# A change to a kernel

A Trainium2 kernel in Tile. Each change is traced through the code before it is run; then its result is given, and at the end why.

## The inputs

From the reference program:

~~~python
kernel_name = 'mk_seq_preln_d4_jaxref_r8_f404c4'
~~~

The reference program's inputs, by name, type and shape:

~~~text
L0_attn_x: float32 [8, 512, 128]
L0_attn_Wq: float32 [128, 128]
L0_attn_gq: float32 [128]
L0_attn_bq: float32 [128]
L0_attn_Wk: float32 [128, 128]
L0_attn_gk: float32 [128]
L0_attn_bk: float32 [128]
L0_attn_Wv: float32 [128, 128]
L0_attn_gv: float32 [128]
L0_attn_bv: float32 [128]
L0_attn_Wp: float32 [128, 128]
L0_attn_bp: float32 [128]
L0_ffn_Wm: float32 [128, 128]
L0_ffn_bm: float32 [128]
L0_ffn_expert_emb: float32 [16, 16]
L0_ffn_W1: float32 [16, 16, 64]
L0_ffn_b1: float32 [16, 64]
L0_ffn_W2: float32 [16, 64, 16]
L0_ffn_b2: float32 [16, 16]
L0_ffn_Wo: float32 [128, 128]
L0_ffn_bo: float32 [128]
L1_attn_w_qkv: float32 [384, 128]
L1_attn_w_out: float32 [128, 128]
L1_ffn_index_b: int32 [256]
L1_ffn_index_t: int32 [256]
L1_ffn_sw1: float32 [64, 128]
L1_ffn_sb1: float32 [64]
L1_ffn_sw2: float32 [64, 128]
L1_ffn_sb2: float32 [64]
L1_ffn_sw3: float32 [128, 64]
L1_ffn_sb3: float32 [128]
L1_ffn_s_ln_g: float32 [64]
L1_ffn_s_ln_b: float32 [64]
L1_ffn_sg_w: float32 [1, 128]
L1_ffn_sg_b: float32 [1]
L1_ffn_eg_w: float32 [8, 128]
L1_ffn_eg_b: float32 [8]
L1_ffn_exp_bias: float32 [8]
L1_ffn_ew1: float32 [8, 64, 128]
L1_ffn_eb1: float32 [8, 64]
L1_ffn_ew2: float32 [8, 64, 128]
L1_ffn_eb2: float32 [8, 64]
L1_ffn_ew3: float32 [8, 128, 64]
L1_ffn_eb3: float32 [8, 128]
L1_ffn_sel_ln_g: float32 [64]
L1_ffn_sel_ln_b: float32 [64]
L2_attn_q_w: float32 [16, 64, 128]
L2_attn_q_b: float32 [16, 1, 64]
L2_attn_k_w: float32 [16, 64, 128]
L2_attn_k_b: float32 [16, 1, 64]
L2_attn_v_w: float32 [16, 64, 128]
L2_attn_v_b: float32 [16, 1, 64]
L2_attn_l_w: float32 [128, 1024]
L2_attn_l_b: float32 [1, 128]
L2_ffn_expert_weights: float32 [1024, 2]
L2_ffn_expert_indices: int32 [1024, 2]
L2_ffn_w1_A: float32 [512, 128]
L2_ffn_w1_B: float32 [512, 512]
L2_ffn_w2_A: float32 [512, 512]
L2_ffn_w2_B: float32 [512, 128]
L3_attn_W1: float32 [128, 128]
L3_attn_W2: float32 [128, 128]
L3_attn_bias: float32 [128]
L3_attn_embeddings_table: float32 [21, 128]
L3_ffn_w_gate: float32 [352, 128]
L3_ffn_w_up: float32 [352, 128]
L3_ffn_w_down: float32 [128, 352]
~~~

## The kernel

This version passes the check below. Parts that the changes do not touch are left out, as marked.

~~~python
from types import SimpleNamespace
from contextlib import ExitStack, contextmanager
import numpy as np
import concourse.bacc as bacc
import concourse.bass as bass
import concourse.tile as tile
from concourse import mybir
from concourse.bass_utils import run_bass_kernel_spmd
F32 = mybir.dt.float32
I32 = mybir.dt.int32
U32 = mybir.dt.uint32
AF = mybir.ActivationFunctionType
ALU = mybir.AluOpType
AX = mybir.AxisListType
P = 128
D = 128
NB = 8
TB = 512
J = TB // P
NT = NB * J
# ... lines 21 to 41 left out
def _layout(w):
# ... lines 43 to 77 left out
    blobs["a2"] = {
# ... lines 79 to 85 left out
    blobs["f2"] = {
# ... lines 87 to 89 left out
        "w2b": _rows(w["L2_ffn_w2_B"]),
# ... lines 91 to 97 left out
    blobs["l3w"] = {
# ... lines 99 to 101 left out
        "down": w["L3_ffn_w_down"],
# ... lines 103 to 123 left out
        at, spans[blob] = 0, {}
# ... lines 125 to 129 left out
def body(ctx, tc, dram, spans, x_in, ib, it, ic, ei, out):
    nc = tc.nc
    const = ctx.enter_context(tc.tile_pool(name="const", bufs=1))
    resid = ctx.enter_context(tc.tile_pool(name="resid", bufs=1))
    stat = ctx.enter_context(tc.tile_pool(name="stat", bufs=3))
    norm = ctx.enter_context(tc.tile_pool(name="norm", bufs=2))
# ... lines 136 to 139 left out
            name="psum", bufs=1, space=bass.MemoryType.PSUM, reuse_waits="tile"
# ... lines 141 to 147 left out
    def bank(tag="one"):
        if tag == "one" and "own" in banks:
            return banks["own"]
        return banks["pool"].tile([P, TB], F32, tag=tag, name="ps1", bufs=banks["tags"][tag])
# ... lines 152 to 154 left out
        rows, cols = dram[blob].shape
# ... lines 156 to 158 left out
    x = [resid.tile([P, J, D], F32, tag=f"x{b}", name=f"x{b}") for b in range(NB)]
    c = load("c", nc.scalar)
    c.update(load("ce", nc.scalar, first))
    for b in range(NB):
# ... lines 163 to 180 left out
    f2, a2 = {}, {}
# ... lines 182 to 196 left out
    def mm(out_, lhs, rhs, start=True, stop=True):
        nc.tensor.matmul(out_, lhs, rhs, start=start, stop=stop)
    def by_token(terms, bias, width=D, tiles=J):
        ps = bank()
        pv = ps[:, : tiles * width].rearrange("p (j n) -> p j n", j=tiles)
        n = len(terms)
        for j in range(tiles):
            for i, (lhs, rhs) in enumerate(terms):
                last = bias is None and j == tiles - 1 and i == n - 1
                mm(pv[:, j, :], lhs(j), rhs, start=(j == 0 and i == 0), stop=last)
        if bias is not None:
            mm(pv, ones, bias.unsqueeze(1).to_broadcast([1, tiles, width]), start=False, stop=True)
        return pv
    def add_to_residual(b, pv):
        nc.vector.tensor_tensor(x[b], x[b], pv, ALU.add)
    def cols(t, j):
        return t[:, j * P : (j + 1) * P]
    def layer0():
        with ExitStack() as st:
# ... lines 216 to 220 left out
            h = once.tile([P, NB, TB], F32, tag="h", name="h")
            acc = once.tile([P, NB, TB], F32, tag="acc", name="acc")
            depth = once.tile([P, NB, TB], F32, tag="depth", name="depth")
            gates = [tc.dram_tile([P, TB], F32, name=f"gates{b}") for b in range(NB)]
# ... lines 225 to 227 left out
            l0 = [{} for _ in range(NB)]
# ... lines 229 to 259 left out
            def stats(b):
# ... lines 261 to 271 left out
            def turned(b):
                ps = bank()
                for j in range(J):
                    nc.tensor.transpose(cols(ps, j), l0[b]["xn"][:, j, :], ident)
                l0[b]["xt"] = norm.tile([P, TB], F32, tag="xt", name="xt")
                nc.scalar.copy(l0[b]["xt"], ps)
            def project(b):
                for k, name in enumerate(("wv", "wq", "wk")):
                    ps = bank()
                    mm(ps, a0[name], l0[b]["xt"])
# ... lines 282 to 303 left out
            def turn_v(b):
                ps = bank()
# ... lines 306 to 309 left out
            def gram(b):
                vt = l0[b]["vt"]
                ps = bank()
                for j in range(J):
                    mm(ps[:, :P], cols(vt, j), cols(vt, j), start=(j == 0), stop=(j == J - 1))
# ... lines 315 to 318 left out
            def gram_out(b):
                ps = bank()
                mm(ps[:, :P], l0[b]["vv"], a0["wp"])
                l0[b]["m"] = ap.tile([P, P], F32, tag="m", name="m")
                nc.vector.tensor_copy(l0[b]["m"], ps[:, :P])
            def attended(b):
                m = l0[b]["m"]
                add_to_residual(b, by_token([(lambda j: cols(hs[1][:, b, :], j), m)], None))
            def hidden(b):
                ps = bank()
                mm(ps, f0["wm"], l0[b]["xt"])
                nc.scalar.activation(h[:, b, :], ps, AF.Identity, bias=f0["bm"])
            def logits(b):
                ps = bank()
                for j in range(J):
                    mm(cols(ps, j), h[:, b, j * P : (j + 1) * P], emb_f)
# ... lines 335 to 340 left out
            def choice(b):
# ... lines 342 to 370 left out
                ps = bank()
# ... lines 372 to 388 left out
            ):
                hs = [hp.tile([P, NB, TB], F32, tag=f"h{k}", name=f"h{k}") for k in range(3)]
                bst = [hp.tile([P, NB, 6], F32, tag=f"bst{k}", name=f"bst{k}") for k in range(3)]
                def run(stages, iterations):
                    for i in iterations:
                        for f, lag in stages:
                            if 0 <= i + lag < NB:
                                f(i + lag)
                run(
                    (
                        (scale, 2),
                        (stats, 3),
# ... lines 401 to 404 left out
                    range(-3, NB + 2),
# ... lines 406 to 408 left out
                run(
                    (
# ... lines 411 to 415 left out
                        (stats, 0),
# ... lines 417 to 423 left out
                        (lambda b: keep_clock(6), -3 - NB // 2),
                    ),
                    range(-4, NB + 3),
# ... lines 427 to 431 left out
            wp = st.enter_context(tc.tile_pool(name="f0", bufs=2))
# ... lines 433 to 441 left out
            def first_half(b, e):
                hm = wp.tile([P, 4, TB], F32, tag="hm", name="hm", bufs=3)
                p1, p3 = bank("first"), threes[e % 2]
                for i in (1, 2, 3, 0):
                    r = slice(32 * i, 32 * (i + 1))
                    mm(
# ... lines 448 to 455 left out
            def second_half(b, e, hm, gs):
                po = bank()
                for i in range(4):
                    mm(
# ... lines 460 to 467 left out
                if (b, e) == (NB - 1, 15):
                    l0[b]["last"] = pr
                elif e > 0:
                    nc.gpsimd.tensor_tensor(acc[:, b, :], acc[:, b, :], pr, ALU.add)
            def finish(b):
                terms = [(lambda j: acc[:, b, j * P : (j + 1) * P], f0["wo"])]
                if "last" in l0[b]:
                    terms.append((lambda j: cols(l0[b]["last"], j), f0["wo"]))
                add_to_residual(b, by_token(terms, None))
            def places():
                for name, src, n, dst in (("fb", idx_bc, 256, at_row), ("fc", idx_col, 2, at_col)):
# ... lines 479 to 481 left out
                    for k, size in ((0, NB), (1, TB)):
# ... lines 483 to 512 left out
            units = [(b, e) for b in range(NB) for e in range(16)]
            with tc.manual_schedule():
                gs = {}
                choices = [(choice(b), 16 * (b - 1) - 5) for b in range(1, NB)]
# ... lines 517 to 531 left out
                def fetch(done):
                    k = len(gs)
                    if k < 4 * NB and k // 4 in written and (k < 3 or 4 * (k - 2) <= done):
# ... lines 535 to 557 left out
                finish(NB - 1)
# ... lines 559 to 582 left out
    def scaled(dst, src, by, n, j0=0):
# ... lines 584 to 592 left out
    t = [{} for _ in range(NB)]
    def stats(b):
# ... lines 595 to 599 left out
    def turned(pool, tag, src, bufs=2):
        ps = bank()
# ... lines 602 to 606 left out
    def turn_(b):
        t[b]["xt"] = turned(norm, "xt", t[b]["xn"])
    def first_norms():
        stats(0)
        yield "V"
        stats(1)
# ... lines 613 to 626 left out
    def keep_clock(n):
        ps = bank()
        for _ in range(n):
            mm(cols(ps, 0), ident, ident)
# ... lines 631 to 638 left out
    def layer1():
        with tc.tile_pool(name="l1", bufs=2) as wp, tc.tile_pool(name="l1c", bufs=1) as once:
# ... lines 641 to 647 left out
            def project_q(b):
                pq = bank()
                mm(pq, l1["wqkv"][:, :P], t[b]["xt"])
                t[b]["eq"] = exponential("q", pq, [P, TB])
# ... lines 652 to 656 left out
            def project_kv(b):
                pk = bank2()
                pkv = pk.rearrange("p a (j n) -> p (a j) n", j=2)
                for j in range(J):
                    mm(pkv[:, j, :], cols(t[b]["xt"], j), l1["wqkv"][:, P:])
# ... lines 662 to 669 left out
            def gather(b):
                ps = bank()
                for j in range(J):
                    mm(
# ... lines 674 to 684 left out
            def attend(b):
                po = bank2()
                for j in range(J):
                    mm(
# ... lines 689 to 706 left out
            def turn_o(b):
                ps = bank()
# ... lines 709 to 712 left out
            def output(b):
                ot = t[b]["ot"]
                add_to_residual(b, by_token([(lambda j: cols(ot, j), l1["wout"])], None))
# ... lines 716 to 725 left out
            def gated(z, pv, n):
                s = wp.tile([P, J, 64], F32, tag="s", name="s")
                nc.scalar.activation(s[:, :n, :], pv[:, :, :64], AF.Tanh, scale=0.5)
                def rest_of_it():
                    nc.vector.scalar_tensor_tensor(
                        s[:, :n, :], s[:, :n, :], 1.0, pv[:, :, :64], ALU.add, ALU.mult
                    )
                    nc.vector.scalar_tensor_tensor(
                        z, s[:, :n, :], 0.5, pv[:, :, 64:], ALU.mult, ALU.mult
                    )
                return rest_of_it
            def f_product(b):
# ... lines 738 to 740 left out
                t[b]["gated"] = gated(t[b]["z"], pv, J)
            def f_gate(b):
                f_product(b)
                t[b]["gated"]()
# ... lines 745 to 749 left out
            def z_turned(zn, i, n):
                ps = bank()
# ... lines 752 to 777 left out
            def chosen_biases():
                c_["two"] = [bank2(), bank2()]
                for m in range(2):
                    for k, name in enumerate(("eb1", "eb2")):
                        mm(c_["two"][m][:, k, :], ones, rows[name], stop=False)
# ... lines 783 to 788 left out
            def chosen_products():
                xm = once.tile([P, 256], F32, tag="xm", name="xm")
                ps = bank()
# ... lines 792 to 794 left out
                ps = bank()
                g9 = ps[:, :18].rearrange("p (m e) -> p m e", m=2)
                for m in range(2):
                    mm(g9[:, m, :], cols(xm, m), l1["gates"], start=(m == 0), stop=False)
                mm(
# ... lines 800 to 806 left out
                for m in range(2):
                    two = c_["two"][m]
                    mm(two[:, 0, :], cols(xm, m), l1["ew1"], start=False)
                    mm(two[:, 1, :], cols(xm, m), l1["ew2"], start=False)
# ... lines 811 to 815 left out
                c_["gated"] = gated(c_["zs"][:, 2:, :], pz, 2)
# ... lines 817 to 820 left out
                c_["one"] = one = once.tile(wide, F32, tag="one", name="one")
# ... lines 822 to 829 left out
                    at = wp.tile([P, 8], U32, tag="at", name="at")
# ... lines 831 to 841 left out
            def chosen_shared():
                c_["gated"]()
# ... lines 844 to 855 left out
            def chosen_mix():
# ... lines 857 to 865 left out
                pp = bank()
# ... lines 867 to 882 left out
            def chosen_turn():
# ... lines 884 to 886 left out
                for m in range(2):
# ... lines 888 to 894 left out
                    pt = bank()
# ... lines 896 to 900 left out
                    pts.append(zte)
            def chosen_out():
# ... lines 903 to 908 left out
                po = bank()
                for m in range(2):
                    pom = po[:, m * D : (m + 1) * D]
                    for i in range(4):
                        mm(
# ... lines 914 to 919 left out
                    mm(
# ... lines 921 to 931 left out
            stages = (
# ... lines 933 to 938 left out
                (stats, 2),
# ... lines 940 to 953 left out
            with tc.manual_schedule():
# ... lines 955 to 959 left out
                for i in range(NB):
                    for f, lag in stages:
                        if 0 <= i + lag < NB and (f, i) != (turn_, 0):
# ... lines 963 to 1008 left out
                t[6]["gated"]()
# ... lines 1010 to 1015 left out
                t[7]["gated"]()
# ... lines 1017 to 1034 left out
                t[0]["next"] = turned(norm, "xt", xn)
# ... lines 1036 to 1048 left out
    def fp4_scale(pool, src, blocks, bufs=1):
# ... lines 1050 to 1078 left out
    def late_weights(wp):
        for name in ("gate", "up", "down"):
            n = I3 if name == "down" else 3 * D
# ... lines 1082 to 1088 left out
            ps = bank()
            if name == "down":
                for i, w in chunks:
                    nc.tensor.transpose(ps[:w, i * P : (i + 1) * P], wq[:, i * P : i * P + w], ident)
                wt["down"] = const.tile([P, 3, P], F32, tag="wd", name="wd")
                nc.vector.tensor_copy(
                    wt["down"][:, :2, :], ps[:, : 2 * P].rearrange("p (i n) -> p i n", i=2)
                )
                nc.vector.tensor_copy(wt["down"][:96, 2, :], ps[:96, 2 * P : 3 * P])
# ... lines 1098 to 1117 left out
        yield "P"
        pg = bank()
        nc.tensor.transpose(pg[:64, :P], gate.rearrange("p t e -> p (t e)"), ident)
        gt = norm.tile([P, J, D], F32, tag="xn", name="gt")[:64, 0, :]
        nc.vector.tensor_copy(gt, pg[:64, :P])
        for t in range(8):
            nc.sync.dma_start(
                gates2[:, t // J, (t % J) * P : (t % J + 1) * P], gt[8 * t : 8 * (t + 1), :]
            )
        yield "V"
    def late():
        with tc.tile_pool(name="a2", bufs=2) as wp, tc.tile_pool(name="l3", bufs=1) as lp:
            N = NB * 8
            qb = wp.tile([P, 8], F32, tag="qb", name="qb", bufs=1)
            xts, vs_, qks, exs, outs = {}, {}, {}, {}, {}
            steps = {}
            def at(frame, hook, *fs):
                steps.setdefault((frame, hook), []).extend(fs)
            def hook(frame, kind):
                for f in steps.pop((frame, kind), ()):
                    f()
            def norm_steps(b, dst, bias=None, part=(0, J)):
                t = {}
                tiles = range(*part)
                js = slice(*part)
                def stats():
                    s6 = stat.tile([P, J, 6], F32, tag="s6", name="s6")
                    t["mv"] = mv = stat.tile([P, J, 2], F32, tag="mv", name="mv")
                    t["rs"] = rs = stat.tile([P, J], F32, tag="rs", name="rs")
                    for j in tiles:
                        nc.vector.bn_stats(s6[:, j, :], x[b][:, j, :])
                    for j in tiles:
                        nc.vector.bn_aggr(mv[:, j, :], s6[:, j, :])
                    t["nb"] = nb = stat.tile([P, J], F32, tag="nb", name="nb")
                    nc.vector.tensor_scalar(nb[:, js], mv[:, js, 0], -1.0, None, ALU.mult)
                    rstd_(rs[:, js], mv[:, js, 1])
                    nc.gpsimd.tensor_tensor(nb[:, js], nb[:, js], rs[:, js], ALU.mult)
                def scale():
                    rs, nb = t["rs"], t["nb"]
                    t["xn"] = xn = norm.tile([P, J, D], F32, tag="xn", name="xn")
                    for j in tiles:
                        nc.scalar.activation(
                            xn[:, j, :],
                            x[b][:, j, :],
                            AF.Identity,
                            bias=nb[:, j : j + 1],
                            scale=rs[:, j : j + 1],
                        )
                    if bias is not None:
                        nc.gpsimd.tensor_tensor(
                            x[b][:, js, :],
                            x[b][:, js, :],
                            bc[bias].unsqueeze(1).to_broadcast([P, len(tiles), D]),
                            ALU.add,
                        )
                def turn_():
                    ps = bank()
                    for j in tiles:
                        nc.tensor.transpose(cols(ps, j), t["xn"][:, j, :], ident)
                    nc.scalar.copy(dst(), ps[:, part[0] * P : part[1] * P])
                return stats, scale, turn_, t
            def new_xt(b):
                def make():
                    xts[b] = wp.tile([P, TB], F32, tag="xt", name="xt")
                    return xts[b]
                return make
# ... lines 1184 to 1190 stand in the diff
                            pv[:, j, :],
                            cols(xts[b], j),
                            cols(a2["v"], cc),
                            start=(j == 0),
                            stop=(j == J - 1),
                        )
                    vs_[n] = v = wp.tile([P, J, P], F32, tag="v", name="v")
                    bias = cols(bc["vb"], cc).unsqueeze(1).to_broadcast([P, J, P])
                    nc.vector.tensor_tensor(v, pv, bias, ALU.add)
# ... lines 1200 to 1208 stand in the diff
                    nc.vector.tensor_scalar(k, pk, a2["kb"][:, cc : cc + 1], None, ALU.add)
                    qks[n] = q, k
            def scores(n, half, between):
                q, k = qks[n]
                if half == 0:
                    ex = {}
                    sm = wp.tile([P, J, 2], F32, tag="sm", name="sm")
                    vs = wp.tile([P, J, 2, 64], F32, tag="vs", name="vs")
                    exs[n] = ex, sm, vs
                ex, sm, vs = exs[n]
                tiles = (2 * half, 2 * half + 1)
                made = {}
                for kt in tiles:
                    ps = bank2()
                    for i in range(2):
                        r = slice(64 * i, 64 * (i + 1))
                        mm(ps[:, i, :], k[r, kt * P : (kt + 1) * P], q[r, :])
                    nm = wp.tile([P, 2], F32, tag="nm", name="nm", bufs=4)
                    nc.vector.tensor_reduce(nm, ps, AX.X, ALU.max, negate=True)
                    made[kt] = ps, nm
                for kt in tiles:
                    ps, nm = made[kt]
                    ex[kt] = wp.tile([P, 2, TB], F32, tag="ex", name="ex", bufs=7)
                    for i in range(2):
                        nc.scalar.activation(
                            ex[kt][:, i, :],
                            ps[:, i, :],
                            AF.Exp,
                            bias=nm[:, i : i + 1],
                            accum_out=sm[:, kt, i : i + 1],
                        )
                    if kt == tiles[0]:
                        between()
            def weigh(n, half):
                ex, sm, vs = exs[n]
                tiles = slice(2 * half, 2 * half + 2)
                nc.vector.reciprocal(sm[:, tiles, :], sm[:, tiles, :])
                nc.gpsimd.tensor_tensor(
                    vs[:, tiles, :, :],
                    vs_[n][:, tiles, :].rearrange("p j (i n) -> p j i n", i=2),
                    sm[:, tiles, :].unsqueeze(3).to_broadcast([P, 2, 2, 64]),
                    ALU.mult,
                )
            def context(n):
                ex, sm, vs = exs.pop(n)
                ps = bank("c")
                for kt in range(J):
                    for i in range(2):
                        mm(
                            ps[64 * i : 64 * (i + 1), :],
                            vs[:, kt, i, :],
                            ex[kt][:, i, :],
                            start=(kt == 0),
                            stop=(kt == J - 1),
                        )
                ct = wp.tile([P, TB], F32, tag="ct", name="ct")
                nc.scalar.copy(ct, ps)
                return ct
            def output(n, ct):
                b, cc = divmod(n, 8)
                if cc == 0:
                    outs[b] = bank("o")
                for j in range(J):
                    mm(
                        cols(outs[b], j),
                        cols(ct, j),
                        cols(a2["l"], cc),
                        start=(cc == 0 and j == 0),
                        stop=(cc == 7 and j == J - 1),
                    )
                if cc == 7 and n < N - 1:
                    add_to_residual(b, outs[b].rearrange("p (j d) -> p j d", j=J))
            w1b = f2["w1b"].rearrange("p (c f) -> p c f", c=4)
            w2a = f2["w2a"].rearrange("p (f e) -> p f e", f=4)
            ges = {}
            def fetch(b):
                ges[b] = lp.tile([P, 4, TB], F32, tag="ge", name="ge")
                for i in range(2):
                    nc.sync.dma_start(
                        ges[b][64 * i : 64 * (i + 1), :, :],
                        gates2.rearrange("(c i) b t -> i b c t", i=2)[i, b]
                        .unsqueeze(0)
                        .to_broadcast([64, 4, TB]),
                    )
            def experts(b, xt, meanwhile):
                cg = lp.tile([P, 4, TB], F32, tag="cg", name="cg")
                hms, pcs = {}, {}
                def low(cc):
                    pa = bank()
                    mm(pa, cols(f2["w1a"], cc), xt)
                    a = lp.tile([P, TB], F32, tag="lowa", name="lowa", bufs=2)
                    nc.vector.tensor_copy(a, pa)
                    return a
                def up(cc, a, fs):
                    for f in fs:
                        hms[cc, f] = wp.tile([P, 2, TB], F32, tag="ex", name="hm", bufs=7)
                        p1 = bank2()
                        for i in range(2):
                            r = slice(64 * i, 64 * (i + 1))
                            mm(p1[:, i, :], w1b[r, cc, f * P : (f + 1) * P], a[r, :])
                        nc.scalar.activation(hms[cc, f], p1, AF.Gelu)
                def down(cc, fs):
                    if fs[0] == 0:
                        pcs[cc] = bank("c")
                    for f in fs:
                        for i in range(2):
                            e = 2 * cc + i
                            mm(
                                pcs[cc][64 * i : 64 * (i + 1), :],
                                w2a[:, f, e * 64 : (e + 1) * 64],
                                hms[cc, f][:, i, :],
                                start=(f == 0),
                                stop=(f == 3),
                            )
                    if fs[-1] == 3:
                        nc.vector.tensor_tensor(cg[:, cc, :], pcs[cc], ges[b][:, cc, :], ALU.mult)
                a = low(0)
                for cc in range(5):
                    nxt = low(cc + 1) if cc < 3 else None
                    for fs in ((0, 1), (2, 3)):
                        if cc < 4:
                            up(cc, a, fs)
                        if cc == 0 and fs[0] == 0:
                            meanwhile()
# ... lines 1333 to 1351 stand in the diff
            def tap_weights():
                w = lp.tile([P, 4, TB], F32, tag="cg", name="tapw")
                for k, i in enumerate(turned_taps):
                    tap_w[i] = w[:, k // 4, (k % 4) * P : (k % 4 + 1) * P]
                    yield lambda i=i: nc.scalar.activation(
                        tap_w[i], l3["w2"], AF.Copy, scale=l3["taps"][:, i : i + 1]
                    )
            def shared3(b):
                t = {}
                def xp():
                    if "xp" not in t:
                        t["xp"] = lp.tile([P, pad + TB], F32, tag="xp", name="xp", bufs=2)
                        nc.gpsimd.memset(t["xp"][:, :pad], 0.0)
                    return t["xp"]
                def tile_(name, make):
                    if name not in t:
                        t[name] = make()
                    return t[name]
                return xp, tile_
            def layer3(b, xp, tile_, part=(0, J), conv_bank="one", h_tag="h"):
                t = {}
                j0, j1 = part
                lo, hi = j0 * P, j1 * P
                n = hi - lo
                whole = part == (0, J)
                pairs = range(j0 // 2, j1 // 2)
                def block(tag, bufs=1):
                    return lambda: lp.tile([P, TB], F32, tag=tag, name=tag, bufs=bufs)
                def tap(i):
                    return xp()[:, pad - i + lo : pad - i + hi], l3["taps"][:, i : i + 1]
                def conv_v(*taps):
                    acc = tile_("acc", block("acc", 2))[:, lo:hi]
                    for i in taps:
                        src, w = tap(i)
                        if "acc" in t:
                            nc.vector.scalar_tensor_tensor(acc, src, w, acc, ALU.mult, ALU.add)
                        else:
                            nc.vector.tensor_scalar(acc, src, w, None, ALU.mult)
                        t["acc"] = acc
                def conv_s(*taps):
                    for i in taps:
                        src, w = tap(i)
                        if "acs" not in t:
                            t["acs"] = p = tile_("acs", block("acs", 2))[:, lo:hi]
                            nc.scalar.activation(p, src, AF.Copy, scale=w)
                        else:
                            p = block("prod", 3)()[:, :n]
                            nc.scalar.activation(p, src, AF.Copy, scale=w)
                            nc.gpsimd.tensor_tensor(t["acs"], t["acs"], p, ALU.add)
                def conv_p(*taps):
                    t["conv"] = ps = bank(conv_bank)
                    for j in range(j0, j1):
                        for i in (0, *taps):
                            mm(
                                cols(ps, j),
                                xp()[:, pad - i + j * P : pad - i + (j + 1) * P],
                                tap_w[i] if i else l3["w1"],
                                start=(j == j0 and i == 0),
                                stop=False,
                            )
                def join():
                    nc.vector.tensor_tensor(t["acc"], t["acc"], t["acs"], ALU.add)
                def added(ps):
                    nc.vector.tensor_tensor(
                        x[b][:, j0:j1, :],
                        x[b][:, j0:j1, :],
                        ps[:, lo:hi].rearrange("p (j d) -> p j d", d=D),
                        ALU.add,
                    )
                def conv_out():
                    if "conv" not in t:
                        conv_p()
                    for j in range(j0, j1):
                        mm(
# ... lines 1426 to 1432 left out
                def quant_x1():
                    src = t2["xn"][:, j0:j1, :].rearrange("p j d -> p (j d)")
                    t["fx"] = fp4_scale(lp, src, n // 16, 1 if whole else 2)
                def quant_x2():
                    t["xq"] = t["fx"][1].rearrange("p n k -> p (n k)")
                    fp4_round(lp, t["xq"], *t["fx"], n // 16)
                def turn_x():
                    ps = bank()
                    for j in range(j1 - j0):
                        nc.tensor.transpose(cols(ps, j), cols(t["xq"], j), ident)
                    t["xt"] = xt = tile_("xt", block("xt3", 2))[:, lo:hi]
                    nc.scalar.copy(xt, ps[:, :n])
# ... lines 1445 to 1449 left out
                    return flat[:, : J * I3].rearrange("p (j i) -> p j i", j=J)
                def gated(j):
                    h = tile_("h", h_tile)
                    if whole:
                        pg, pu = bank(), bank()
                    else:
                        two = bank2()
                        pg, pu = two[:, 0, :], two[:, 1, :]
                    mm(pg[:, :I3], cols(t["xt"], j - j0), wt["gate"])
                    mm(pu[:, :I3], cols(t["xt"], j - j0), wt["up"])
                    s = lp.tile([P, I3], F32, tag="s", name="s", bufs=2)
                    nc.scalar.activation(s, pg[:, :I3], AF.Tanh, scale=0.5)
                    def rest():
                        nc.vector.scalar_tensor_tensor(s, s, 1.0, pg[:, :I3], ALU.add, ALU.mult)
                        nc.vector.scalar_tensor_tensor(
                            h[:, j, :], s, 0.5, pu[:, :I3], ALU.mult, ALU.mult
                        )
                    t["rest", j] = rest
                def gated_v(j):
                    t.pop(("rest", j))()
                def pair(i):
                    h = tile_("h", h_tile)
                    return h[:, 2 * i : 2 * i + 2, :].rearrange("p j i -> p (j i)")
                def quant_h1(i):
                    t["fh", i] = fp4_scale(lp, pair(i), 44)
                def quant_h2(i):
                    fp4_round(lp, pair(i), *t["fh", i], 44)
                def quant_h2_tile(i, j):
                    sc, a = t["fh", i]
                    k = slice(22 * j, 22 * (j + 1))
                    h = tile_("h", h_tile)
                    fp4_round(lp, h[:, 2 * i + j, :], sc[:, k], a[:, k, :], 22)
                def turn_h(i):
                    h = tile_("h", h_tile)
                    ht = tile_("ht", lambda: lp.tile([P, J, 3, P], F32, tag="ht", name="ht"))
                    for j in (2 * i, 2 * i + 1):
                        pt = bank()
                        for k, w in chunks:
                            nc.tensor.transpose(
                                pt[:w, k * P : (k + 1) * P], h[:, j, k * P : k * P + w], ident
                            )
                        nc.scalar.copy(
                            ht[:, j, :2, :], pt[:, : 2 * P].rearrange("p (i n) -> p i n", i=2)
                        )
                        nc.scalar.copy(ht[:96, j, 2, :], pt[:96, 2 * P : 3 * P])
                def down():
                    ht = tile_("ht", None)
                    po = bank()
                    for j in range(j0, j1):
                        for k, w in chunks:
                            mm(
                                cols(po, j),
                                ht[:w, j, k, :],
                                wt["down"][:w, k, :],
                                start=(j == j0 and k == 0),
                                stop=(j == j1 - 1 and k == 2),
                            )
                    added(po)
                    nc.sync.dma_start(
                        out[b * TB + lo : b * TB + hi, :].rearrange("(j p) d -> p j d", p=P),
                        x[b][:, j0:j1, :],
                    )
                stats, scale, turn_, _ = norm_steps(
                    b, lambda: xp()[:, pad + lo : pad + hi], "b3", part
                )
                stats2, scale2, _, t2 = norm_steps(b, None, None, part)
# ... lines 1516 to 1558 stand in the diff
            start = [8 * b + (9 if b < 2 else 8) for b in range(NB)]
            experts_after = {}
            for b in range(2):
                made = {}
                def make(made=made):
                    made["xt"] = lp.tile([P, TB], F32, tag="xt3", name="xt3", bufs=2)
                    return made["xt"]
                stats, scale, turn_, _ = norm_steps(b, make)
                at(8 * b + 9, "V", stats)
                at(8 * b + 9, "G", scale)
                at(8 * b + 9, "E", turn_)
                experts_after[8 * b + 9] = (b, made)
            for b in range(NB - 1):
                last = planned(b, start[b])
            weights = []
            at(24, "G", lambda: weights.extend(tap_weights()))
            for k in range(len(turned_taps)):
                at(25 + k, "G", lambda: weights.pop(0)())
            def end():
                xp, tile_ = shared3(NB - 1)
                A, B = (
                    layer3(NB - 1, xp, tile_, (2 * i, 2 * i + 2), "co"[i], "ge") for i in range(2)
                )
                L = last
                f = start[NB - 2]
                for key in [k for k in steps if k[0] >= f + 8]:
                    del steps[key]
                ct = context(N - 1)
                output(N - 1, ct)
                for h in (A, B):
                    h.added(outs[NB - 1])
                    h.stats()
                L.gated(0)
                A.scale()
                L.gated_v(0)
                A.turn_()
                L.gated(1)
                B.scale()
                L.gated_v(1)
                B.turn_()
                L.gated(2)
                A.conv_p(*turned_taps)
                A.conv_v(*range(13, 17))
                A.conv_s(*range(17, 21))
                L.gated_v(2)
                L.gated(3)
                B.conv_p(*turned_taps)
                L.quant_h1(0)
                B.conv_v(*range(13, 17))
                B.conv_s(*range(17, 21))
                A.join()
                A.conv_out()
                A.stats2()
                L.gated_v(3)
                L.quant_h2(0)
                B.join()
                A.scale2()
                B.conv_out()
                B.stats2()
                A.quant_x1()
                A.quant_x2()
                L.turn_h(0)
                B.scale2()
                L.quant_h1(1)
                A.turn_x()
                A.gated(0)
                A.gated(1)
                B.quant_x1()
                B.quant_x2()
                A.gated_v(0)
                A.gated_v(1)
                B.turn_x()
                L.quant_h2(1)
                A.quant_h1(0)
                B.gated(2)
                B.gated(3)
                B.gated_v(2)
                A.quant_h2(0)
                L.turn_h(1)
                B.gated_v(3)
                L.down()
                B.quant_h1(1)
                A.turn_h(0)
                B.quant_h2_tile(1, 0)
                B.quant_h2_tile(1, 1)
                A.down()
                B.turn_h(1)
                B.down()
            def rows_in(b):
                made = {}
                def make():
                    made["put"] = put_rows(b, lp, nc.vector, "cg")
                def product():
                    scaled_add(b, put_product(made["put"]), inv)
                return make, product
            for b in range(1, NB):
                make, product = rows_in(b)
                at(b - 1, "V", make)
                at(b - 1, "E", product)
            with tc.manual_schedule():
                nc.vector.tensor_scalar(qb, a2["qb"], 0.125, None, ALU.mult)
                fetch(0)
                xts[0] = t[0]["next"]
# ... lines 1662 to 1673 stand in the diff
                    weigh(n, 1)
                    hook(n, "E")
# ... lines 1676 to 1682 stand in the diff
    with tc.manual_schedule():
        layer0()
        later = ctx.enter_context(tc.tile_pool(name="later", bufs=1, side="right"))
        f2.update(load("f2", nc.sync, later))
        a2.update(load("a2", nc.sync, later))
        with psum({"two": 2, "one": 4}):
            layer1()
        early.close()
        with psum({"two": 2, "c": 1, "o": 1, "one": 2}):
            late()
def build(inputs):
    w = {k: np.asarray(v) for k, v in inputs.items()}
    arrays, spans = _joined(_layout(w))
    arrays["x"] = np.ascontiguousarray(w["L0_attn_x"].reshape(NT * P, D))
    arrays["ib"] = np.ascontiguousarray(w["L1_ffn_index_b"].reshape(1, 256))
    arrays["it"] = np.ascontiguousarray(w["L1_ffn_index_t"].reshape(1, 256))
    by_row = np.stack([w["L1_ffn_index_b"], w["L1_ffn_index_t"]]).reshape(2, 2, P)
    arrays["ic"] = np.ascontiguousarray(by_row.transpose(2, 0, 1))
    arrays["ei"] = np.ascontiguousarray(
        w["L2_ffn_expert_indices"].reshape(8, P, 2).transpose(1, 0, 2)
    )
    nc = bacc.Bacc("TRN2", target_bir_lowering=False, num_devices=1)
    dram = {
        k: nc.dram_tensor(f"in_{k}", a.shape, mybir.dt.from_np(a.dtype), kind="ExternalInput").ap()
        for k, a in arrays.items()
    }
    out = nc.dram_tensor("out", (NT * P, D), F32, kind="ExternalOutput").ap()
    with tile.TileContext(nc) as tc, ExitStack() as ctx:
        body(ctx, tc, dram, spans, dram["x"], dram["ib"], dram["it"], dram["ic"], dram["ei"], out)
    return nc, {f"in_{k}": a for k, a in arrays.items()}
def kernel(**inputs):
    nc, arrays = build(inputs)
    r = run_bass_kernel_spmd(nc, [arrays], core_ids=[0])
    return r.results[0]["out"].reshape(NB, TB, D)
~~~

## The check

Each version is built for the chip and then run in the instruction-level simulator with its race detector on. The run must end, and the outputs must be finite and agree with the reference within bounds. A version can fail by a data race, a semaphore race, a deadlock, NaN or inf, wrong values, a read of memory that it has not written, or a refusal by the build. The simulator fills memory that was never written with NaN and refuses most reads of bytes that still belong to an earlier tile. Tile gives a tile its slot at its first write; tiles of one tag take their slots in the order in which the code first writes them, while other ready work may be reordered; a deadlock over slots is found when the kernel is built.

## Change 1, to the kernel above

~~~diff
--- before.py
+++ after.py
@@ -1184,7 +1184,7 @@
             def values(n):
                 if n < N:
                     b, cc = divmod(n, 8)
-                    ps = bank()
+                    ps = bank("c")
                     pv = ps.rearrange("p (j n) -> p j n", j=J)
                     for j in range(J):
                         mm(
@@ -1200,9 +1200,9 @@
             def queries(n):
                 if n < N:
                     b, cc = divmod(n, 8)
-                    pq, pk = bank(), bank()
+                    pk, pq = bank(), bank()
+                    mm(pk, cols(a2["k"], cc), xts[b])
                     mm(pq, cols(a2["q"], cc), xts[b])
-                    mm(pk, cols(a2["k"], cc), xts[b])
                     q = wp.tile([P, TB], F32, tag="q", name="q", bufs=3)
                     k = wp.tile([P, TB], F32, tag="k", name="k", bufs=3)
                     nc.scalar.activation(q, pq, AF.Identity, bias=qb[:, cc : cc + 1], scale=0.125)
@@ -1333,19 +1333,21 @@
                         if cc > 0:
                             down(cc - 1, fs)
                     a = nxt
-                ps = bank()
-                for j in range(J):
-                    for i in range(4):
-                        mm(
-                            cols(ps, j),
-                            cols(cg[:, i, :], j),
-                            cols(f2["w2b"], i),
-                            start=(j == 0 and i == 0),
-                            stop=(j == J - 1 and i == 3),
-                        )
-                add_to_residual(b, ps.rearrange("p (j d) -> p j d", j=J))
                 if b == 0:
                     fetch(1)
+                def last():
+                    ps = bank("c")
+                    for j in range(J):
+                        for i in range(4):
+                            mm(
+                                cols(ps, j),
+                                cols(cg[:, i, :], j),
+                                cols(f2["w2b"], i),
+                                start=(j == 0 and i == 0),
+                                stop=(j == J - 1 and i == 3),
+                            )
+                    add_to_residual(b, ps.rearrange("p (j d) -> p j d", j=J))
+                return last
             pad = 20
             turned_taps = tuple(range(1, 13))
             tap_w = {}
@@ -1516,43 +1518,44 @@
                 return SimpleNamespace(**{k: v for k, v in locals().items() if callable(v)})
             def planned(b, f0_):
                 s = layer3(b, *shared3(b))
-                late_x = 7 if b == NB - 2 else 8
+                soon = b < 2 or b == NB - 2
+                z = 9 - soon
                 plan = [
-                    (1, "V", s.stats),
+                    (1, "V", s.stats) if b < 2 else (0, "E", s.stats),
                     (1, "G", s.scale),
                     (1, "E", s.turn_),
                     (2, "V", lambda: s.conv_v(1, 2, 3, 4)),
                     (2, "G", lambda: s.conv_s(6, 7)),
                     (2, "E", lambda: s.conv_s(8, 9, 10)),
-                    (3, "V", lambda: s.conv_v(5)),
+                    (2, "E", lambda: s.conv_v(5)),
                     (3, "G", lambda: s.conv_s(11, 12)),
                     (3, "E", lambda: s.conv_s(13, 14, 15)),
                     (4, "G", lambda: s.conv_s(16, 17)),
                     (4, "E", lambda: s.conv_s(18, 19, 20)),
                     (5, "V", s.join),
                     (5, "E", s.conv_out),
-                    (6, "V", s.stats2),
+                    (5, "E", s.stats2),
                     (6, "G", s.scale2),
-                    (7, "V", s.quant_x1),
-                    (late_x, "V", s.quant_x2),
-                    (late_x, "E", s.turn_x),
-                    (11, "V", lambda: s.quant_h1(0)),
-                    (12, "V", lambda: s.quant_h2(0)),
-                    (13, "V", lambda: s.quant_h1(1)),
-                    (14, "V", lambda: s.quant_h2(1)),
-                    (14, "P", lambda: s.turn_h(0)),
-                    (15, "P", lambda: s.turn_h(1)),
-                    (15, "E", s.down),
+                    (6, "E", s.quant_x1) if soon else (7, "V", s.quant_x1),
+                    (z - 1, "V", s.quant_x2),
+                    (z - 1, "E", s.turn_x),
+                    (z + 2, "V", lambda: s.quant_h1(0)),
+                    (z + 3, "V", lambda: s.quant_h2(0)),
+                    (z + 4, "V", lambda: s.quant_h1(1)),
+                    (z + 5, "V", lambda: s.quant_h2(1)),
+                    (z + 5, "P", lambda: s.turn_h(0)),
+                    (z + 6, "P", lambda: s.turn_h(1)),
+                    (z + 6, "E", s.down),
                 ]
                 for j in range(J):
-                    plan.append((9 + j, "P", lambda j=j: s.gated(j)))
-                    plan.append((9 + j, "V", lambda j=j: s.gated_v(j)))
+                    plan.append((z + j, "P", lambda j=j: s.gated(j)))
+                    plan.append((z + j, "V", lambda j=j: s.gated_v(j)))
                 for frame, kind, f in plan:
                     at(f0_ + frame, kind, f)
                 return s
             for b in range(1, NB):
                 stats, scale, turn_, _ = norm_steps(b, new_xt(b), "lb")
-                n = max(8 * b - 9, 3)
+                n = max(8 * b - 10, 3)
                 at(n, "V", stats)
                 at(n + 1, "G", scale)
                 at(n + 1, "E", turn_)
@@ -1662,12 +1665,15 @@
                 queries(0)
                 for n in range(N):
                     scores(n, 0, lambda: (n > 0 or (values(0), queries(1)), hook(n, "P")))
+                    if n - 1 in experts_after:
+                        waiting()
                     hook(n, "V")
                     if n - 1 in exs:
                         ct = context(n - 1)
                     weigh(n, 0)
                     hook(n, "G")
-                    scores(n, 1, lambda: queries(n + 2))
+                    scores(n, 1, lambda: None)
+                    queries(n + 2)
                     if n > 0:
                         output(n - 1, ct)
                     values(n + 1)
@@ -1676,7 +1682,7 @@
                     if n in experts_after:
                         eb, made = experts_after[n]
                         kept = []
-                        experts(eb, made["xt"], lambda: kept.append(context(n)))
+                        waiting = experts(eb, made["xt"], lambda: kept.append(context(n)))
                         ct = kept[0]
                 end()
             assert not steps, steps
~~~

### Trace

1. The hunks, in diff order.
 - `values`: its PSUM tile moves from tag "one" to tag "c".
 - `queries`: pk is taken and multiplied before pq, both on tag "one".
 - `experts`: the closing product with `f2["w2b"]` becomes a returned closure `last` on tag "c"; `fetch(1)` (tag "ge") now precedes it.
 - `planned`: `late_x` gives way to `soon` and `z`; stats, conv_v(5), stats2, the quant steps, the gated steps and down move.
 - New xt norms start at `max(8 * b - 10, 3)`, one frame earlier for b>=2.
 - Main loop: `waiting()` is called before hook V, `queries(n + 2)` leaves the `between` slot of scores, and the result of `experts` is kept.

2. Tag "c" has one slot (`psum({"two": 2, "c": 1, "o": 1, "one": 2})`). Can a first write of "c" be emitted while the holder's last read stands later in the code?
 - Frame 0: `values(0)` writes c and its `tensor_tensor(v, pv, bias...)` follows at once.
 - Frame n: `context(n-1)` writes c and `nc.scalar.copy(ct, ps)` follows; then output, then `values(n+1)`, which also drains itself.
 - Frame 9: `meanwhile()` runs context(9) at cc=0, before `pcs[0] = bank("c")` at cc=1. Each pcs is read by the `cg` multiply in its own trip, so pcs[3] is drained at cc=4.
 - Frame 10: `waiting()` takes c and `add_to_residual` drains it. `exs.pop(9)` already happened, so `if n - 1 in exs` skips context.
 - In `end`, context(63) drains before A.conv_p takes "c", and `values(64)` is empty by `if n < N`.
 Every holder is drained before the next one.

3. Accumulation bits in "c". `values` starts with `start=(j == 0)`, presumably j=0 of the first product; on j=1..3 the bits are clear and the first write overwrites. The Trainium skill's PSUM page says such a first_mm clears the whole bank on the quadrants written, here all 128 partitions. `context` then starts both 64-partition halves at kt=0, each over its own two quadrants, so bits left by `values` are cleared. `last` starts at j=0, i=0 and covers 128 partitions. Columns do not inherit old sums.

4. Tag "one" has two slots. `gated(j)` takes both at hook P and holds them until `gated_v` in hook V. Does the new call between P and V want one?
 - b=0: start 9, z=8, gated frames 17, 18, 19, 20. `waiting()` for expert block 1 runs in frame 18, exactly between gated(1) and gated_v(1).
 - It uses `ps = bank("c")`, not "one", and touches neither held bank.
 - turn_h also takes "one" at P: b=0 frames 22, 23; b=1 gated 25..28, turn_h 30, 31; b=2 (start 24, z=9) gated 33..36, turn_h 38, 39. These never share a frame.
 - `queries(n + 2)` now follows hooks V and G; pq and pk are read by an activation and a tensor_scalar in the same call. The swap changes slot order and the order of the two products only; names stay with their weights.

5. Does the deferred product read cg after its slot goes to another tile? Tag "cg" in lp (bufs=1) is also used by `put_rows(b, lp, nc.vector, "cg")` at frames 0..6 and by tapw at frame 24. Experts run at 9 and 17, and their closures at 10 and 18. No writer falls between. Each closure captures its own `cg` and `b`. `fetch(1)` replaces ges[0], whose last read is the cc=3 multiply, already emitted; `last` does not read ges.

6. Is x[b] complete when its statistics are taken?
 - b<2: stats at start+1 V, frames 10 and 18; `waiting()` stands directly before `hook(n, "V")`.
 - b>=2: stats at start+0 E, frame 8b+8. `output(8b+7)` is emitted in that frame ahead of `hook(n, "E")` and does the cc==7 residual add. For b=2, output(23) is in frame 24, then stats.
 - stats2 is at start+5 E, listed after `s.conv_out` in the same hook; `setdefault(...).extend` keeps list order. The tail of conv_out is left out, but its place before stats2 is kept.
 - conv_v(5) at 2 E follows conv_v(1..4) at 2 V and precedes join at 5 V. xp is filled at 1 E.

7. xt one frame earlier. xts[3] has n=14 and turns in frame 15 E, reusing the slot of xts[1] (wp, bufs=2; xts[0] comes from norm). Last readers of xts[1]: queries(15) in frame 13 and values(15) in frame 14. In general the turn is at 8b-9 and the last read at 8b-10. Residual rows for b=7 are added at frame 6 E, well before its stats at 46.

8. Norm tag "xn", two slots. Frame 15 G now makes both xts[3]'s xn and block 0's scale2 xn. Both are read in 15 E (`turn_`, and quant_x1 because `soon`). Two tiles, two slots. Frame 23 repeats this for b=1. Block 2: scale2 30 G, quant_x1 31 V, xt scale 31 G; no third holder.
 The stat tags with three slots hold rs and nb from stats to scale: frame 14 V (xt) and 14 E (stats2) to 15 G, two sets live.

9. fp4 tiles: the body of fp4_scale is left out, so the strictest reading is one shared slot. Intervals for fx and fh:
 - b0: fx 15E-16E, fh 19-20 and 21-22.
 - b1: fx 23E-24E, fh 27-28 and 29-30.
 - b2: fx 31V-32E, fh 35-36 and 37-38.
 - b5: fx 55V-56E, fh 59-60 and 61-62V.
 - b6: fx 62E-63E.
 Is b6 too early? quant_h2(1) of b5 is in 62 V, before 62 E. No interval overlaps another.

10. xt3, bufs=2: made at 9E, 16E (b0), 17E (expert 1), 24E (b1), 32E (b2). The 24E tile and the 32E one each find a free slot: b0's is last read by gated(3) in frame 20, expert 1's in frame 17. h spans 17-23, 25-31, 33-39 and so on, without overlap.

11. q and k, bufs=3: in frame n the live ones are n, n+1, n+2. queries(n+2) takes the slot of n-1, whose scores ended a frame ago; the later call only loosens this.

12. The tail. b=6: start 56, z=8; turn_x at 63 E, gated from 64. `end` deletes keys with k[0] >= 64 and issues L.gated(0) itself, so nothing is run twice or lost. b=5: z=9, down at 48+15=63 E, consumed. `assert not steps` holds. `waiting` is bound at frame 9 before its use at 10.

13. Weighing. The riskiest new access is the delayed product in frame 18, while gated(1) holds both "one" banks and block 1's stats are about to read x[1]. It is closed by `ps = bank("c")` and by the call standing before `hook(n, "V")`. The fp4 and xn lifetimes at frames 15 and 62 are tight but fit. Residual doubt lies in the left-out lines (fp4 tags, conv_out's end). No fault was found, so the forecast is a pass.

Verdict before the run: it passes the check (chance of passing: 88 in 100).

### Result

The version passed the check. It also gave the right result on a Trainium2 chip.

## Why change 1 passed

A near version deadlocked:

~~~text
DeadlockException: Deadlock detected!
Tile ps1_7392 (needed by I-7393, InstMatmult from kernel.py::198) is waiting for a slot of tag 'one' of pool 'psum' (bufs=2); all of that tag's slots are held by ps1_7383, ps1_7384.
If the tiles on a line above must be live at the same time, raise bufs= for their tag or give some of them another tag.
  line 1720, in kernel: nc, arrays = build(inputs)
  line 1716, in build: with tile.TileContext(nc) as tc, ExitStack() as ctx:
~~~

From that version to this one:

~~~diff
--- before.py
+++ after.py
@@ -1337,5 +1337,5 @@
                     fetch(1)
                 def last():
-                    ps = bank()
+                    ps = bank("c")
                     for j in range(J):
                         for i in range(4):
~~~

The easiest place to break is frame 18. The closure returned for expert block 1 runs there as `waiting()`, after hook P and before `hook(n, "V")`. Block 0 has `start` 9 and `z` 8, so `gated(1)` falls in frame 18. Its `pg, pu = bank(), bank()` takes both slots of tag "one", and their last reads stand in `gated_v(1)`, in the V hook after the closure.

The line that keeps this right is `ps = bank("c")` in `last`. Tag "c" has one slot, and it is free there: `meanwhile()` copied context(17) out, the `cg` multiply drained each `pcs`, and `context(n - 1)` is skipped because `exs.pop` already ran. `add_to_residual` drains the slot before `values(n + 1)` takes it.

The near version differs only in `ps = bank()`. Its message says a matmul's tile waits for tag 'one' (bufs=2), with both slots held by ps1_7383 and ps1_7384. These are likely the `pg` and `pu` of `gated(1)`; the message names neither frame nor function. Their releasing reads come later in the code than the closure's `add_to_residual`, on the same vector engine, whose order `tc.manual_schedule()` fixes; `add_to_residual` needs the waiting matmul, so no slot is ever freed.

The deciding rule comes from the message and the stated slot behaviour: a tile cannot get a slot whose holders' last reads are ordered behind it.

The trace in hindsight. The forecast was right. Step 4 decided it: it placed the closure "exactly between gated(1) and gated_v(1)" and saw that it takes "c", not "one". Step 2 completed it by showing that each holder of "c" is drained before the next. The recounted frames hold: gated 17 to 20 for block 0, closures at 10 and 18, b=5 down at 63, xts[3] turned at 15. 

Step 9 rested on the left-out body of `fp4_scale`, and step 6 on the left-out tail of `conv_out`. The pass settles both for this version in the simulator; the separate chip run gave the right result. The near version's deadlock confirms the frame 18 risk.

To carry over. When a change delays a product into a later frame, list which PSUM tiles taken earlier in that frame are still unread at the new call, and check that the product's tag has a slot whose last read stands before it in the code.
